# A change to a kernel

A Trainium2 kernel in raw Bass. Each change is traced through the code before it is run; then its result is given, and at the end why.

## The inputs

The reference program's inputs, by name, type and shape:

~~~text
L0_attn_x: float32 [32, 256, 128]
L0_attn_W_in: float32 [128, 512]
L0_attn_b_in: float32 [512]
L0_attn_conv_w: float32 [256, 1, 4]
L0_attn_conv_b: float32 [256]
L0_attn_W_xp: float32 [256, 32]
L0_attn_b_xp: float32 [32]
L0_attn_W_dt: float32 [256, 256]
L0_attn_b_dt: float32 [256]
L0_attn_A_log: float32 [256, 16]
L0_attn_D_skip: float32 [256]
L0_attn_W_out: float32 [256, 128]
L0_attn_b_out: float32 [128]
L0_attn_alpha: float32 [128]
L0_attn_beta: float32 [128]
L0_ffn_Wg: float32 [128, 8]
L0_ffn_W1: float32 [8, 128, 176]
L0_ffn_W2: float32 [8, 128, 176]
L0_ffn_W3: float32 [8, 176, 128]
L0_ffn_Ws1: float32 [128, 352]
L0_ffn_Ws2: float32 [128, 352]
L0_ffn_Ws3: float32 [352, 128]
~~~

## The kernel

This version passes the check below. Parts that the changes do not touch are left out, as marked.

~~~python
import math
from contextlib import ExitStack
import numpy as np
import concourse.bass as bass
from concourse import mybir
def macaron_kernel(nc, x, W_in, b_in, conv_w, conv_b, W_xp, b_xp, W_dt, b_dt, A_log, D_skip, W_out, b_out,
                   alpha, beta, Wg, W1, W2, W3, Ws1, Ws2, Ws3, out):
    F32, BF16, U32 = mybir.dt.float32, mybir.dt.bfloat16, mybir.dt.uint32
    ALU, ACT = mybir.AluOpType, mybir.ActivationFunctionType
    BATCH, LEN, C = x.shape
    E, _, H = W1.shape
    HS = Ws1.shape[1]
    DI = W_in.shape[1] // 2
    NS = A_log.shape[1]
    TAPS = conv_w.shape[2]
    P = 128
    NSEQ = 2
    TG = NSEQ * LEN
    TILES = TG // P
    G = BATCH // NSEQ
    HALVES = DI // P
    EH = E * H
    NCHUNK = -(-(EH + HS) // P)
    ECHUNK = EH // P
    LAST = EH + HS - (NCHUNK - 1) * P
    SLOTS = 2 * NS
    DI_TG = HALVES * TG
    PAD = TAPS - 1
    LN_EPS, STD_EPS = 1e-5, 1e-6
    PARTS = 3
    KP = 32 * PARTS
    ORDER = list(range(ECHUNK, NCHUNK)) + list(range(ECHUNK))
    def rows(j):
        return LAST if j == NCHUNK - 1 else P
    PLAN = {
# ... lines 36 to 43 left out
    DECAYS = {0: 2, 4: 4, 8: 6, 12: 8, 16: 10, 20: 12, 22: 14}
    MISC_ENTRY = ["xT0", "logits0", "wT0"]
    MISC_LEAD = ["yT0", "xT2", "in0", "in1", "in2", "in3", "dt0", "dt1", "xproj", "bcT"]
    MISC_TAIL = ["outproj", "outT", "xT1", "logits1", "wT1", "yT1"]
    def enters(k):
        return not isinstance(k, int) or 0 <= k + 2 < G
    def lead(k):
        return not isinstance(k, int) or 0 <= k + 1 < G
    def scans(k):
        return not isinstance(k, int) or 0 <= k < G
    def tail(k):
        return not isinstance(k, int) or k >= 1
    def misc_list(k):
        names = (enters(k) * MISC_ENTRY) + (lead(k) * MISC_LEAD) + (tail(k) * MISC_TAIL)
        return [n for s in range(SLOTS) for n in PLAN.get(s, []) if n in names]
    def before(k, names_of):
        if isinstance(k, int):
            return sum(len(names_of(i)) for i in range(-2, k))
        return sum(len(names_of(i)) for i in range(-2, 1)) + (k - 1) * len(names_of(1))
    def turn(k, name):
        return before(k, misc_list) + misc_list(k).index(name) + 1
    def turn_last(k, name):
        after = misc_list(k - 1 if isinstance(k, int) else 0)
        return before(k, misc_list) - (len(after) - 1 - after.index(name))
    def ffn_no(k, f):
        if isinstance(k, int) and k < 1:
            return k + 1
        if isinstance(k, int) and k >= G - 1:
            return 2 * (G - 1) + (k - (G - 1))
        return 2 * k + f
    def route_no(k, step):
        return ffn_no(k, 1) if step.endswith("1") else ffn_no(k + 1, 0)
    def fcount(k, f, per, n):
        return ffn_no(k, f) * per + n
    def f_parity(k, f):
        return ffn_no(k, f) % 2 if isinstance(k, int) else f
    def up_unit(k, slot):
        if UP0 <= slot < UP0 + NCHUNK and lead(k):
            return 0, slot - UP0
        if UP1 <= slot < UP1 + NCHUNK and tail(k):
            return 1, slot - UP1
        return None
    def gate_unit(k, slot):
        return up_unit(k, slot - 1) if slot else None
    def back_unit(k, slot):
        return up_unit(k, slot - 2) if slot > 1 else None
    def iterations(engine, body):
        body(-2, 0)
        body(-1, 1)
        body(0, 0)
        with engine.Fori(1, G - 3, 2) as k:
            body(k, 1)
            body(k + 1, 0)
        for k in range(G - 3, G + 1):
            body(k, k % 2)
    ctx = ExitStack()
    with ctx:
        def sb(name, shape, dt=F32):
            return ctx.enter_context(nc.sbuf_tensor(name, shape, dt))
        def pb(name, shape=(P, TG)):
            return ctx.enter_context(nc.psum_tensor(name, list(shape), F32))
        def sem(name):
            return ctx.enter_context(nc.semaphore(name))
        XS = 4
        xres = sb("xres", [P, XS, TILES, C])
# ... lines 109 to 130 left out
        sel_w = sb("sel_w", [KP, ECHUNK, P], BF16)
        pow_mhalf = sb("pow_mhalf", [P, TILES])
        pow_half = sb("pow_half", [P, TILES])
        euler = sb("euler", [P, TILES])
        lanes = sb("lanes", [P, TILES * 2, E])
        carrier = sb("carrier", [P, 1])
        bnst = sb("bnst", [P, 4, TILES, 6])
        mv = [sb(f"mv{f}", [P, TILES, 2]) for f in range(2)]
        mv1 = sb("mvx", [P, 2, TILES, 2])
        rstd1 = sb("rstdx", [P, 2, TILES])
        mvr = sb("mvr", [P, TILES, 2])
        varp = sb("varp", [P, 4, TILES])
        rstd = [sb(f"rstd{f}", [P, TILES]) for f in range(2)]
        stdr = sb("stdr", [P, 3, TILES])
        xn = [sb(f"xn{f}", [P, TILES, C]) for f in range(3)]
        xnT = [sb(f"xnT{f}", [P, TG]) for f in range(3)]
        logit = sb("logit", [P, TILES, E])
        top = sb("top", [P, TILES, 8])
        topi = sb("topi", [P, TILES, 8], U32)
        topf = sb("topf", [P, TILES, 2])
        drop = sb("drop", [P, TILES])
# ... lines 152 to 161 left out
        NSILU = 4
# ... lines 163 to 179 left out
        NA, NC = 4, 4
# ... lines 181 to 188 left out
        rtok = sb("rtok", [P, TILES, C])
# ... lines 190 to 196 left out
        pads_zero = sem("pads_zero")
        x_loaded = sem("x_loaded")
        x_stored = sem("x_stored")
        misc_full = sem("misc_full")
        misc_taken = sem("misc_taken")
        var_ready = [sem(f"var_ready{i}") for i in range(4)]
        rstd_ready = [sem(f"rstd_ready{i}") for i in range(4)]
        norm_ready = [sem(f"norm_ready{i}") for i in range(3)]
        drop_ready = sem("drop_ready")
        edrop_ready = sem("edrop_ready")
        wparts_ready = sem("wparts_ready")
        h1_full, h2_full, wb_full = sem("h1_full"), sem("h2_full"), sem("wb_full")
        silu_done, mid_done, gate_done, down_done = sem("silu_done"), sem("mid_done"), sem("gate_done"), sem("down_done")
        y_taken = sem("y_taken")
# ... lines 211 to 216 left out
        ln_ready, ln_scaled, ln_shifted = sem("ln_ready"), sem("ln_scaled"), sem("ln_shifted")
        mamba_added = sem("mamba_added")
        dve_stats, dve_route, dve_conv, dve_bc, dve_fin = (sem(n) for n in (
            "dve_stats", "dve_route", "dve_conv", "dve_bc", "dve_fin"))
        class Chain:
            def __init__(self, engine, sem, per, number):
                self.engine, self.sem, self.per, self.at, self.n = engine, sem, per, number * per, 0
            def link(self, ins):
                self.n += 1
                ins.then_inc(self.sem, 1)
                self.engine.wait_ge(self.sem, self.at + self.n)
            def end(self):
                assert self.n == self.per, (self.n, self.per)
        N_CONSTS, N_MADE = 22, 19
        ROUTE_LINKS, FIN_LINKS = 13, 4
        block = ctx.enter_context(nc.Block())
        @block.sync
        def _(sp):
            def load(g, slot):
                sp.dma_start(xres[:, slot, :, :],
                             x[bass.ds(g * NSEQ, NSEQ)].rearrange("b (t p) c -> p (b t) c", p=P)).then_inc(x_loaded, 16)
            def store(g, slot, k):
                sp.wait_ge(misc_taken, turn(k, "yT1"))
                sp.wait_ge(x_loaded, 16 * min(g + XS, G) if isinstance(k, int) else 16 * (g + XS))
                sp.dma_start(out[bass.ds(g * NSEQ, NSEQ)].rearrange("b (t p) c -> p (b t) c", p=P),
                             xres[:, slot, :, :]).then_inc(x_stored, 16)
                sp.wait_ge(x_stored, 16 * (g + 1))
            for g in range(XS):
                load(g, g)
                sp.wait_ge(x_loaded, 16 * (g + 1))
            with sp.Fori(1, G - XS + 1) as k:
                store(k - 1, (k - 1) % XS, k)
                load(k - 1 + XS, (k - 1) % XS)
            for k in range(G - XS + 1, G + 1):
                store(k - 1, (k - 1) % XS, k)
        @block.gpsimd
        def _(pool):
            made = 0
            def made_one(ins):
                nonlocal made
                made += 1
                ins.then_inc(consts_made, 1)
                pool.wait_ge(consts_made, made)
            made_one(nc.gpsimd.memset(ident[:], 0.0))
            made_one(nc.gpsimd.memset(ident_bf[:], 0.0))
            made_one(nc.gpsimd.memset(sel_bc[:], 0.0))
            made_one(nc.gpsimd.memset(sel_w[:], 1.0))
            made_one(nc.gpsimd.memset(pow_mhalf[:], -0.5))
            made_one(nc.gpsimd.memset(pow_half[:], 0.5))
            made_one(nc.gpsimd.memset(euler[:], math.e))
            made_one(nc.gpsimd.iota(lanes[:], [[0, TILES * 2], [1, E]], base=0, channel_multiplier=0,
                                    allow_small_or_imprecise_dtypes=True))
            for m in (ident, ident_bf):
# ... lines 270 to 279 left out
                part = sel_w[32 * q:32 * q + 32, :, :]
                made_one(nc.gpsimd.affine_select(out=part, in_=part, compare_op=ALU.is_ge, fill=0.0, base=H - 1,
                                                 pattern=[[-P, ECHUNK], [-1, P]], channel_multiplier=H))
            def power(dst, src, exponent, ready, done, value):
                pool.wait_ge(ready, value)
                nc.gpsimd.tensor_tensor(dst, src, exponent, ALU.pow).then_inc(done, 1)
            def body(k, odd):
                nxt = 1 - odd
                behind = (k - 1) % XS if tail(k) else 0
                for slot in range(SLOTS):
                    for step in PLAN.get(slot, []):
                        if step == "stats0" and enters(k):
                            power(rstd[0][:], varp[:, 0, :], pow_mhalf[:], var_ready[0], rstd_ready[0], k + 3)
                        elif step == "stats1" and tail(k):
                            power(rstd[1][:], varp[:, 1, :], pow_mhalf[:], var_ready[1], rstd_ready[1], k)
                        elif step == "stats2" and lead(k):
                            power(rstd1[:, 1 - odd, :], varp[:, 2, :], pow_mhalf[:], var_ready[2],
                                  rstd_ready[2], k + 2)
                        elif step == "stats3" and tail(k):
                            power(stdr[:, 0, :], varp[:, 3, :], pow_half[:], var_ready[3], rstd_ready[3], k)
                        elif (step == "route0" and enters(k)) or (step == "route1" and tail(k)):
                            n = route_no(k, step) + 1
                            pool.wait_ge(drop_ready, n)
                            nc.gpsimd.tensor_tensor(edrop[:], euler[:], drop[:], ALU.pow).then_inc(edrop_ready, 1)
                        elif step == "ln_norm" and tail(k):
                            pool.wait_ge(ln_ready, k)
                            nc.gpsimd.tensor_tensor(rtok[:], rtok[:], alpha_b[:].unsqueeze(1).to_broadcast(
                                [P, TILES, C]), ALU.mult).then_inc(ln_scaled, 1)
                            pool.wait_ge(ln_scaled, k)
                            nc.gpsimd.tensor_tensor(rtok[:], rtok[:], beta_b[:].unsqueeze(1).to_broadcast(
                                [P, TILES, C]), ALU.add).then_inc(ln_shifted, 1)
                            pool.wait_ge(ln_shifted, k)
                            nc.gpsimd.tensor_tensor(xres[:, behind, :, :], xres[:, behind, :, :], rtok[:], ALU.add
                                                    ).then_inc(mamba_added, 1)
                    if scans(k) and slot % 2 == 0:
                        s = slot // 2
                        c_all = crow[:, s % NC, :].unsqueeze(1).to_broadcast([P, HALVES, TG])
                        pool.wait_ge(scan_done, NS * k + s + 1)
                        pool.wait_ge(crow_ready, NS * k + s + 1)
                        if s == 0:
                            nc.gpsimd.tensor_tensor(yacc[odd][:], hist[:, s % 2, :, :], c_all, ALU.mult
                                                    ).then_inc(prod_done, 1)
                        else:
                            if s > 2 or not isinstance(k, int) or k > 0:
                                pool.wait_ge(acc_done, (NS - 1) * k + s - 2 + (s == 1))
                            nc.gpsimd.tensor_tensor(prod[:, s % 2, :, :], hist[:, s % 2, :, :], c_all, ALU.mult
                                                    ).then_inc(prod_done, 1)
                        if s > 1:
                            accumulate(k, odd, s - 1)
                        if s == NS - 1:
                            accumulate(k, odd, s)
            def accumulate(k, odd, s):
                pool.wait_ge(prod_done, NS * k + s + 1)
                if s > 1:
                    pool.wait_ge(acc_done, (NS - 1) * k + s - 1)
                nc.gpsimd.tensor_tensor(yacc[odd][:], yacc[odd][:], prod[:, s % 2, :, :], ALU.add
                                        ).then_inc(acc_done, 1)
            iterations(pool, body)
        @block.scalar
        def _(act):
            n_const = 0
            def const(dst, src):
                nonlocal n_const
                n_const += 1
                act.dma_start(dst, src).then_inc(consts_loaded, 16)
# ... lines 345 to 367 left out
            assert n_const == N_CONSTS, n_const
            act.wait_ge(consts_loaded, 16 * n_const)
            nc.scalar.activation(a_exp[:], a_log[:], ACT.Exp).then_inc(a_exped, 1)
            act.wait_ge(a_ready, 1)
            act.wait_ge(pads_zero, 5)
            def take(k, name):
                act.wait_ge(misc_full, turn(k, name))
            def decays(g, par, states):
                for s in states:
                    if s >= NA or not isinstance(g, int) or g > 0:
                        act.wait_ge(scan_done, NS * g + s - NA + 1)
                    if s == 0:
                        act.wait_ge(delta_ready, g + 1)
                    for half in range(HALVES):
                        d = delta[par][:, half, :].rearrange("p (b t) -> p b t", b=NSEQ)
                        ins = nc.scalar.activation(decay[:, s % NA, half, :, 1:LEN], d[:, :, 1:LEN], ACT.Exp,
                                                   scale=a_neg[:, half, s:s + 1])
                    ins.then_inc(decay_ready, 1)
            def copy_c(g, s):
                act.wait_ge(c_full, NS * g + s + 1)
                if s >= NC or not isinstance(g, int) or g > 0:
                    act.wait_ge(prod_done, NS * g + s - NC + 1)
                nc.scalar.activation(crow[:, s % NC, :], ps_bc[:], ACT.Copy).then_inc(crow_ready, 1)
            def body(k, odd):
                nxt = 1 - odd
                for slot in range(SLOTS):
                    if slot == SLOTS - 2 and lead(k):
                        copy_c(k + 1, 0)
                    elif slot % 2 == 0 and scans(k) and slot < SLOTS - 2:
                        copy_c(k, slot // 2 + 1)
                    if "dt1" in PLAN.get(slot - 1, []) and lead(k):
                        act.wait_ge(softplus_chain, (HALVES + 1) * (k + 2))
                        nc.scalar.activation(dtmp[:], dtmp[:], ACT.Ln, bias=1.0).then_inc(logterm_ready, 1)
                    u = up_unit(k, slot)
                    if u is not None:
                        f, pos = u
                        r = rows(ORDER[pos])
                        n = fcount(k, f, NCHUNK, pos)
                        act.wait_ge(h1_full, n + 1)
                        if not isinstance(n, int) or n >= NSILU:
                            act.wait_ge(gate_done, n - NSILU + 1)
                        place = (pos + NCHUNK * f_parity(k, f)) % NSILU
                        nc.scalar.activation(silu[0:r, place, :], ps_h1[pos % 2][0:r, :],
                                             ACT.Silu).then_inc(silu_done, 1)
                    for step in PLAN.get(slot, []):
                        if step == "xT0" and enters(k) or step == "xT1" and tail(k) or step == "xT2" and lead(k):
                            take(k, step)
                            nc.scalar.activation(xnT[int(step[2])][:], ps_m[:], ACT.Copy).then_inc(misc_taken, 1)
                        elif step == "wT0" and enters(k) or step == "wT1" and tail(k):
                            take(k, step)
                            nc.scalar.activation(wT[int(step[2])][:], ps_m[0:KP, 0:TG // 2].bitcast(BF16),
                                                 ACT.Copy).then_inc(misc_taken, 1)
# ... lines 420 to 423 left out
                        elif step == "yT0" and lead(k) or step == "yT1" and tail(k):
                            f = int(step[2])
                            act.wait_ge(down_done, fcount(k, f, NCHUNK, NCHUNK))
                            nc.scalar.activation(yT[f][:], ps_y[:], ACT.Copy).then_inc(y_taken, 1)
                        elif step == "outproj" and tail(k):
                            take(k, step)
                            nc.scalar.activation(oT[:], ps_m[:], ACT.Identity,
                                                 bias=b_out_c[:, 0:1]).then_inc(misc_taken, 1)
                        elif step in ("in0", "in1") and lead(k):
                            half = int(step[2])
                            take(k, step)
                            nc.scalar.activation(xin[:, half, :, PAD:PAD + LEN],
                                                 ps_m[:].rearrange("p (b t) -> p b t", b=NSEQ), ACT.Identity,
                                                 bias=b_in_c[:, half:half + 1]).then_inc(misc_taken, 1)
                        elif step in ("in2", "in3") and lead(k):
                            half = int(step[2]) - HALVES
# ... lines 440 to 443 left out
                        elif step in ("conv0b", "conv1b") and lead(k):
                            half = int(step[4])
                            act.wait_ge(conv_ready, HALVES * (k + 1) + half + 1)
                            nc.scalar.activation(xconv[nxt][:, half, :],
                                                 conv[:, half, :, :].rearrange("p b t -> p (b t)"), ACT.Silu,
                                                 bias=conv_b_c[:, half:half + 1]).then_inc(xconv_ready, 1)
                        elif step in ("dt0", "dt1") and lead(k):
                            half = int(step[2])
                            take(k, step)
                            nc.scalar.activation(dtmp[:, half, :], ps_m[:], ACT.Abs,
                                                 bias=b_dt_c[:, half:half + 1]).then_inc(softplus_chain, 1)
                            nc.scalar.activation(dpre[:, half, :], ps_m[:], ACT.Identity,
                                                 bias=b_dt_c[:, half:half + 1]).then_inc(misc_taken, 1)
                            if half == HALVES - 1:
                                act.wait_ge(softplus_chain, (HALVES + 1) * (k + 2) - 1)
                                nc.scalar.activation(dtmp[:], dtmp[:], ACT.Exp, scale=-1.0
                                                     ).then_inc(softplus_chain, 1)
# ... lines 461 to 466 left out
        def _(dve):
            nc.vector.memset(xin[:, :, :, 0:PAD], 0.0).then_inc(pads_zero, 1)
            nc.vector.memset(decay[:, :, :, :, 0:1], 0.0).then_inc(pads_zero, 1)
            nc.vector.memset(wparts[:], 0.0).then_inc(pads_zero, 1)
            nc.vector.memset(bcparts[:], 0.0).then_inc(pads_zero, 1)
            dve.wait_ge(a_exped, 1)
            nc.vector.tensor_scalar(a_neg[:], a_exp[:], -1.0, None, ALU.mult).then_inc(a_ready, 1)
            nc.vector.memset(mid[:], 0.0).then_inc(pads_zero, 1)
            dve.wait_ge(consts_loaded, 16 * N_CONSTS)
            dve.wait_ge(consts_made, N_MADE)
            dve.wait_ge(pads_zero, 5)
            def plain_wait():
                dve.wait_ge(pads_zero, 5)
            def statistics(src, which, agg, number, scale, shift):
                chain = Chain(dve, dve_stats, 2, number)
                for t in range(TILES):
                    ins = nc.vector.bn_stats(bnst[:, which, t, :], src[:, t, :])
                chain.link(ins)
                nc.vector.memset(carrier[:], 0.0)
                for t in range(TILES):
                    ins = nc.vector.bn_aggr(agg[:, t, :], bnst[:, which, t, :])
                chain.link(ins)
                chain.end()
                nc.vector.tensor_scalar(varp[:, which, :], agg[:, :, 1], scale, shift, ALU.mult, ALU.add
                                        ).then_inc(var_ready[which], 1)
            STATS = {"stats0": 0, "stats1": 1, "stats2": 2, "stats3": 3}
            def stats_list(k):
                there = {"stats0": enters(k), "stats1": tail(k), "stats2": lead(k), "stats3": tail(k)}
                return [STATS[n] for s in range(SLOTS) for n in PLAN.get(s, []) if there.get(n)]
            def stats_no(k, which):
                return before(k, stats_list) + stats_list(k).index(which)
            def normalise(dst, src, agg, inv):
                for t in range(TILES):
                    ins = nc.vector.tensor_scalar(dst[:, t, :], src[:, t, :], agg[:, t, 0:1], inv[:, t:t + 1],
                                                  ALU.subtract, ALU.mult)
                return ins
            def split(chain, whole, rem, rem2, parts, width):
                hi, md, lo = (parts[:, :, 32 * q:32 * q + width] for q in range(PARTS))
                chain.link(nc.vector.tensor_copy(hi, whole))
                chain.link(nc.vector.tensor_tensor(rem, whole, hi, ALU.subtract))
                chain.link(nc.vector.tensor_copy(md, rem))
                chain.link(nc.vector.tensor_tensor(rem2, rem, md, ALU.subtract))
                return nc.vector.tensor_copy(lo, rem2)
            route_chain = fin_chain = conv_chain = conv_last = None
            def input_term(g, par, s):
                dve.wait_ge(b_full, NS * g + s + 1)
                if s == 0:
                    dve.wait_ge(du_ready, g + 1)
                nc.vector.tensor_tensor(dbx[:, s % 2, :, :], du[par][:],
                                        ps_bc[:].unsqueeze(1).to_broadcast([P, HALVES, TG]), ALU.mult
                                        ).then_inc(dbx_done, 1)
            def body(k, odd):
                nonlocal route_chain, fin_chain, conv_chain, conv_last
                nxt = 1 - odd
                entering, ahead, behind = (k + 2) % XS, (k + 1) % XS, (k - 1) % XS if tail(k) else 0
                for slot in range(SLOTS):
                    d = gate_unit(k, slot)
                    if d is not None:
# ... lines 525 to 531 left out
                        if j >= ECHUNK:
                            if not isinstance(n, int) or n >= NSILU:
                                dve.wait_ge(down_done, n - NSILU + 1)
                            nc.vector.tensor_tensor(gated[0:r, place, :], silu[0:r, place, :], ps_h2[pos % 2][0:r, :],
                                                    ALU.mult).then_inc(gate_done, 1)
                        else:
                            nc.vector.tensor_tensor(mid[:, pos % 2, :], silu[:, place, :], ps_h2[pos % 2][:], ALU.mult
# ... lines 539 to 544 left out
                    if scans(k) and slot % 2 == 0:
# ... lines 546 to 550 left out
                        nc.vector.tensor_tensor_scan(hist[:, s % 2, :, :].rearrange("p h t -> p (h t)"),
                                                     decay[:, s % NA, :, :, :].rearrange("p h b t -> p (h b t)"),
                                                     dbx[:, s % 2, :, :].rearrange("p h t -> p (h t)"), 0.0,
                                                     ALU.mult, ALU.add).then_inc(scan_done, 1)
                    if d is not None and j < ECHUNK:
                        dve.wait_ge(mid_done, fcount(k, f, ECHUNK, pos - (NCHUNK - ECHUNK) + 1))
# ... lines 557 to 561 left out
                    for step in PLAN.get(slot, []):
                        if step == "stats0" and enters(k):
                            plain_wait()
                            dve.wait_ge(x_loaded, 16 * (k + 3))
                            statistics(xres[:, entering, :, :], 0, mv[0], stats_no(k, 0), 1.0, LN_EPS)
                        elif step == "stats1" and tail(k):
                            plain_wait()
                            dve.wait_ge(mamba_added, k)
                            statistics(xres[:, behind, :, :], 1, mv[1], stats_no(k, 1), 1.0, LN_EPS)
                        elif step == "stats2" and lead(k):
                            plain_wait()
                            dve.wait_ge(misc_taken, turn(k, "yT0"))
                            statistics(xres[:, ahead, :, :], 2, mv1[:, nxt, :, :], stats_no(k, 2), 1.0, LN_EPS)
                        elif step == "norm0" and enters(k):
                            dve.wait_ge(rstd_ready[0], k + 3)
                            normalise(xn[0], xres[:, entering, :, :], mv[0], rstd[0]).then_inc(norm_ready[0], 1)
                        elif step == "norm1" and tail(k):
                            dve.wait_ge(rstd_ready[1], k)
                            normalise(xn[1], xres[:, behind, :, :], mv[1], rstd[1]).then_inc(norm_ready[1], 1)
                        elif step == "norm2" and lead(k):
                            dve.wait_ge(rstd_ready[2], k + 2)
                            normalise(xn[2], xres[:, ahead, :, :], mv1[:, nxt, :, :], rstd1[:, nxt, :]
                                      ).then_inc(norm_ready[2], 1)
                        elif step == "route0" and enters(k) or step == "route1" and tail(k):
                            f = int(step[5])
                            dve.wait_ge(misc_full, turn(k, f"logits{f}"))
                            nc.vector.tensor_copy(logit[:], ps_m[:, 0:TILES * E].rearrange("p (t e) -> p t e", e=E)
                                                  ).then_inc(misc_taken, 1)
                            plain_wait()
                            dve.wait_ge(misc_taken, turn(k, f"logits{f}"))
                            chain = Chain(dve, dve_route, ROUTE_LINKS, route_no(k, step))
                            for t in range(TILES):
                                ins = nc.vector.max(top[:, t, :], logit[:, t, :])
                            chain.link(ins)
                            nc.vector.tensor_tensor(drop[:], top[:, :, 1], top[:, :, 0], ALU.subtract
                                                    ).then_inc(drop_ready, 1)
                            for t in range(TILES):
                                ins = nc.vector.max_index(topi[:, t, :], top[:, t, :], logit[:, t, :])
                            chain.link(ins)
# ... lines 601 to 606 left out
                        elif step == "weights0" and enters(k) or step == "weights1" and tail(k):
                            f = int(step[7])
                            chain = route_chain
                            dve.wait_ge(edrop_ready, route_no(k, step) + 1)
                            chain.link(nc.vector.tensor_scalar(den[:], edrop[:], 1.0, None, ALU.add))
                            chain.link(nc.vector.reciprocal(prob[:, :, 0], den[:]))
# ... lines 613 to 637 left out
                        elif step in ("conv0b", "conv1b") and lead(k):
# ... lines 639 to 645 left out
                            conv_chain.end()
                            conv_last.then_inc(conv_ready, 1)
                        elif step == "delta" and lead(k):
                            dve.wait_ge(logterm_ready, k + 2)
# ... lines 650 to 664 left out
                        elif step == "gate_y" and tail(k):
# ... lines 666 to 670 left out
                                                                     ALU.mult, ALU.add)
                            chain.link(ins)
                            nc.vector.tensor_tensor(yg[:], yg[:], zs[nxt][:], ALU.mult).then_inc(yg_ready, 1)
                            fin_chain = chain
                        elif step == "x1n" and tail(k):
                            fin_chain.link(normalise(rtok, xres[:, behind, :, :], mv1[:, nxt, :, :],
                                                     rstd1[:, nxt, :]))
                        elif step == "resid" and tail(k):
                            dve.wait_ge(misc_full, turn(k, "outT"))
                            r2 = rtok[:].rearrange("p t c -> p (t c)")
                            nc.vector.tensor_tensor(r2, r2, ps_m[:], ALU.add).then_inc(misc_taken, 1)
                        elif step == "stats3" and tail(k):
                            plain_wait()
                            dve.wait_ge(misc_taken, turn(k, "outT"))
                            statistics(rtok, 3, mvr, stats_no(k, 3), C / (C - 1), 0.0)
                        elif step == "ln_norm" and tail(k):
                            chain = fin_chain
                            dve.wait_ge(rstd_ready[3], k)
                            chain.link(nc.vector.tensor_scalar(stdr[:, 1, :], stdr[:, 0, :], STD_EPS, None, ALU.add))
                            chain.link(nc.vector.reciprocal(stdr[:, 2, :], stdr[:, 1, :]))
                            chain.end()
                            normalise(rtok, rtok, mvr, stdr[:, 2, :]).then_inc(ln_ready, 1)
            iterations(dve, body)
        @block.tensor
        def _(pe):
            pe.wait_ge(consts_loaded, 16 * N_CONSTS)
            pe.wait_ge(consts_made, N_MADE)
            def claim(k, name):
                n = turn(k, name) - 1
                if not isinstance(n, int) or n > 0:
                    pe.wait_ge(misc_taken, n)
            def to_rows(src, width, idn, dst):
                for t in range(TILES):
                    ins = nc.tensor.transpose(dst[0:width, t * P:(t + 1) * P], src[:, t, :] if len(src.shape) == 3
                                              else src[:, t * P:(t + 1) * P], idn[:])
                return ins
            def row_c(g, par, s):
                if s or not isinstance(g, int) or g > 0:
                    pe.wait_ge(dbx_done, NS * g + s)
                nc.tensor.matmul(ps_bc[:], sel_bc[:, NS + s, :], bcT[par][:], start=True, stop=True
                                 ).then_inc(c_full, 1)
            def row_b(g, par, s):
                pe.wait_ge(crow_ready, NS * g + s + 1)
                nc.tensor.matmul(ps_bc[:], sel_bc[:, s, :], bcT[par][:], start=True, stop=True).then_inc(b_full, 1)
            def body(k, odd):
                nxt = 1 - odd
                for slot in range(SLOTS):
# ... lines 718 to 819 left out
_INS = ["x", "W_in", "b_in", "conv_w", "conv_b", "W_xp", "b_xp", "W_dt", "b_dt", "A_log", "D_skip", "W_out", "b_out",
        "alpha", "beta"]
_FFN = ["Wg", "W1", "W2", "W3", "Ws1", "Ws2", "Ws3"]
def kernel(**inputs):
# ... lines 824 to 827 left out
    for name in [f"L0_attn_{n}" for n in _INS] + [f"L0_ffn_{n}" for n in _FFN]:
        a = np.ascontiguousarray(inputs[name])
        arrays[name] = a
        args.append(nc.dram_tensor(name, a.shape, mybir.dt.from_np(a.dtype), kind="ExternalInput").ap())
    shape = arrays["L0_attn_x"].shape
    out = nc.dram_tensor("out", shape, mybir.dt.float32, kind="ExternalOutput").ap()
# ... lines 834 to 837 left out
~~~

## The check

Each version is built for the chip and then run in the instruction-level simulator with its race detector on. The run must end, and the outputs must be finite and agree with the reference within bounds. A version can fail by a data race, a semaphore race, a deadlock, NaN or inf, wrong values, a read of memory that it has not written, or a refusal by the build. The simulator fills memory that was never written with NaN and refuses most reads of bytes that still belong to an earlier tile.

## Change 1, to the kernel above

~~~diff
--- before.py
+++ after.py
@@ -131,6 +131,10 @@
         sel_w = sb("sel_w", [KP, ECHUNK, P], BF16)
         pow_mhalf = sb("pow_mhalf", [P, TILES])
         pow_half = sb("pow_half", [P, TILES])
+        pow_mone = sb("pow_mone", [P, TILES])
+        ln_eps = sb("ln_eps", [P, TILES])
+        std_eps = sb("std_eps", [P, TILES])
+        unbias = sb("unbias", [P, TILES])
         euler = sb("euler", [P, TILES])
         lanes = sb("lanes", [P, TILES * 2, E])
         carrier = sb("carrier", [P, 1])
@@ -140,6 +144,10 @@
         rstd1 = sb("rstdx", [P, 2, TILES])
         mvr = sb("mvr", [P, TILES, 2])
         varp = sb("varp", [P, 4, TILES])
+        nmean = sb("nmean", [P, 4, TILES])
+        nbias = [sb(f"nbias{f}", [P, TILES]) for f in range(2)]
+        nbias1 = sb("nbiasx", [P, 2, TILES])
+        nbiasr = sb("nbiasr", [P, TILES])
         rstd = [sb(f"rstd{f}", [P, TILES]) for f in range(2)]
         stdr = sb("stdr", [P, 3, TILES])
         xn = [sb(f"xn{f}", [P, TILES, C]) for f in range(3)]
@@ -199,11 +207,14 @@
         x_stored = sem("x_stored")
         misc_full = sem("misc_full")
         misc_taken = sem("misc_taken")
-        var_ready = [sem(f"var_ready{i}") for i in range(4)]
-        rstd_ready = [sem(f"rstd_ready{i}") for i in range(4)]
+        mv_ready = [sem(f"mv_ready{i}") for i in range(4)]
+        nbias_ready = [sem(f"nbias_ready{i}") for i in range(4)]
         norm_ready = [sem(f"norm_ready{i}") for i in range(3)]
+        top_ready = sem("top_ready")
         drop_ready = sem("drop_ready")
         edrop_ready = sem("edrop_ready")
+        pool_norm = sem("pool_norm")
+        x1n_ready = sem("x1n_ready")
         wparts_ready = sem("wparts_ready")
         h1_full, h2_full, wb_full = sem("h1_full"), sem("h2_full"), sem("wb_full")
         silu_done, mid_done, gate_done, down_done = sem("silu_done"), sem("mid_done"), sem("gate_done"), sem("down_done")
@@ -227,8 +238,9 @@
                 self.engine.wait_ge(self.sem, self.at + self.n)
             def end(self):
                 assert self.n == self.per, (self.n, self.per)
-        N_CONSTS, N_MADE = 22, 19
-        ROUTE_LINKS, FIN_LINKS = 13, 4
+        N_CONSTS, N_MADE = 22, 23
+        ROUTE_LINKS, FIN_LINKS = 12, 1
+        NORM_LINKS = (3, 3, 3, 5)
         block = ctx.enter_context(nc.Block())
         @block.sync
         def _(sp):
@@ -263,6 +275,10 @@
             made_one(nc.gpsimd.memset(sel_w[:], 1.0))
             made_one(nc.gpsimd.memset(pow_mhalf[:], -0.5))
             made_one(nc.gpsimd.memset(pow_half[:], 0.5))
+            made_one(nc.gpsimd.memset(pow_mone[:], -1.0))
+            made_one(nc.gpsimd.memset(ln_eps[:], LN_EPS))
+            made_one(nc.gpsimd.memset(std_eps[:], STD_EPS))
+            made_one(nc.gpsimd.memset(unbias[:], C / (C - 1)))
             made_one(nc.gpsimd.memset(euler[:], math.e))
             made_one(nc.gpsimd.iota(lanes[:], [[0, TILES * 2], [1, E]], base=0, channel_multiplier=0,
                                     allow_small_or_imprecise_dtypes=True))
@@ -280,25 +296,52 @@
                 part = sel_w[32 * q:32 * q + 32, :, :]
                 made_one(nc.gpsimd.affine_select(out=part, in_=part, compare_op=ALU.is_ge, fill=0.0, base=H - 1,
                                                  pattern=[[-P, ECHUNK], [-1, P]], channel_multiplier=H))
-            def power(dst, src, exponent, ready, done, value):
-                pool.wait_ge(ready, value)
-                nc.gpsimd.tensor_tensor(dst, src, exponent, ALU.pow).then_inc(done, 1)
+            NORMS = {"stats0": 0, "stats1": 1, "stats2": 2, "stats3": 3}
+            def norms_list(k):
+                there = {"stats0": enters(k), "stats1": tail(k), "stats2": lead(k), "stats3": tail(k)}
+                return [n for s in range(SLOTS) for n in PLAN.get(s, []) if there.get(n)
+                        for _ in range(NORM_LINKS[NORMS[n]])]
+            def norm_at(k, step):
+                return before(k, norms_list) + norms_list(k).index(step)
+            def scale_and_bias(k, step, agg, adjust, inv, bias, ready):
+                which = NORMS[step]
+                var, neg, at = varp[:, which, :], nmean[:, which, :], norm_at(k, step)
+                pool.wait_ge(mv_ready[which], ready)
+                nc.gpsimd.tensor_tensor(var, agg[:, :, 1], adjust[:], ALU.add if which < 3 else ALU.mult
+                                        ).then_inc(pool_norm, 1)
+                nc.gpsimd.tensor_tensor(neg, agg[:, :, 0], pow_mone[:], ALU.mult).then_inc(pool_norm, 1)
+                pool.wait_ge(pool_norm, at + 2)
+                if which < 3:
+                    nc.gpsimd.tensor_tensor(inv, var, pow_mhalf[:], ALU.pow).then_inc(pool_norm, 1)
+                    pool.wait_ge(pool_norm, at + 3)
+                else:
+                    nc.gpsimd.tensor_tensor(stdr[:, 0, :], var, pow_half[:], ALU.pow).then_inc(pool_norm, 1)
+                    pool.wait_ge(pool_norm, at + 3)
+                    nc.gpsimd.tensor_tensor(stdr[:, 1, :], stdr[:, 0, :], std_eps[:], ALU.add
+                                            ).then_inc(pool_norm, 1)
+                    pool.wait_ge(pool_norm, at + 4)
+                    nc.gpsimd.tensor_tensor(inv, stdr[:, 1, :], pow_mone[:], ALU.pow).then_inc(pool_norm, 1)
+                    pool.wait_ge(pool_norm, at + 5)
+                nc.gpsimd.tensor_tensor(bias, neg, inv, ALU.mult).then_inc(nbias_ready[which], 1)
             def body(k, odd):
                 nxt = 1 - odd
                 behind = (k - 1) % XS if tail(k) else 0
                 for slot in range(SLOTS):
                     for step in PLAN.get(slot, []):
                         if step == "stats0" and enters(k):
-                            power(rstd[0][:], varp[:, 0, :], pow_mhalf[:], var_ready[0], rstd_ready[0], k + 3)
+                            scale_and_bias(k, step, mv[0], ln_eps, rstd[0][:], nbias[0][:], k + 3)
                         elif step == "stats1" and tail(k):
-                            power(rstd[1][:], varp[:, 1, :], pow_mhalf[:], var_ready[1], rstd_ready[1], k)
+                            scale_and_bias(k, step, mv[1], ln_eps, rstd[1][:], nbias[1][:], k)
                         elif step == "stats2" and lead(k):
-                            power(rstd1[:, 1 - odd, :], varp[:, 2, :], pow_mhalf[:], var_ready[2],
-                                  rstd_ready[2], k + 2)
+                            scale_and_bias(k, step, mv1[:, nxt, :, :], ln_eps, rstd1[:, nxt, :],
+                                           nbias1[:, nxt, :], k + 2)
                         elif step == "stats3" and tail(k):
-                            power(stdr[:, 0, :], varp[:, 3, :], pow_half[:], var_ready[3], rstd_ready[3], k)
+                            scale_and_bias(k, step, mvr, unbias, stdr[:, 2, :], nbiasr[:], k)
                         elif (step == "route0" and enters(k)) or (step == "route1" and tail(k)):
                             n = route_no(k, step) + 1
+                            pool.wait_ge(top_ready, n)
+                            nc.gpsimd.tensor_tensor(drop[:], top[:, :, 1], top[:, :, 0], ALU.subtract
+                                                    ).then_inc(drop_ready, 1)
                             pool.wait_ge(drop_ready, n)
                             nc.gpsimd.tensor_tensor(edrop[:], euler[:], drop[:], ALU.pow).then_inc(edrop_ready, 1)
                         elif step == "ln_norm" and tail(k):
@@ -372,6 +415,13 @@
             act.wait_ge(pads_zero, 5)
             def take(k, name):
                 act.wait_ge(misc_full, turn(k, name))
+            def plain_wait():
+                act.wait_ge(pads_zero, 5)
+            def normalise(dst, src, bias, inv):
+                for t in range(TILES):
+                    ins = nc.scalar.activation(dst[:, t, :], src[:, t, :], ACT.Identity, bias=bias[:, t:t + 1],
+                                               scale=inv[:, t:t + 1])
+                return ins
             def decays(g, par, states):
                 for s in states:
                     if s >= NA or not isinstance(g, int) or g > 0:
@@ -390,6 +440,7 @@
                 nc.scalar.activation(crow[:, s % NC, :], ps_bc[:], ACT.Copy).then_inc(crow_ready, 1)
             def body(k, odd):
                 nxt = 1 - odd
+                entering, ahead, behind = (k + 2) % XS, (k + 1) % XS, (k - 1) % XS if tail(k) else 0
                 for slot in range(SLOTS):
                     if slot == SLOTS - 2 and lead(k):
                         copy_c(k + 1, 0)
@@ -413,6 +464,29 @@
                         if step == "xT0" and enters(k) or step == "xT1" and tail(k) or step == "xT2" and lead(k):
                             take(k, step)
                             nc.scalar.activation(xnT[int(step[2])][:], ps_m[:], ACT.Copy).then_inc(misc_taken, 1)
+                        elif step == "norm0" and enters(k):
+                            plain_wait()
+                            act.wait_ge(nbias_ready[0], k + 3)
+                            normalise(xn[0], xres[:, entering, :, :], nbias[0], rstd[0]).then_inc(norm_ready[0], 1)
+                        elif step == "norm1" and tail(k):
+                            plain_wait()
+                            act.wait_ge(nbias_ready[1], k)
+                            normalise(xn[1], xres[:, behind, :, :], nbias[1], rstd[1]).then_inc(norm_ready[1], 1)
+                        elif step == "norm2" and lead(k):
+                            plain_wait()
+                            act.wait_ge(nbias_ready[2], k + 2)
+                            normalise(xn[2], xres[:, ahead, :, :], nbias1[:, nxt, :], rstd1[:, nxt, :]
+                                      ).then_inc(norm_ready[2], 1)
+                        elif step == "x1n" and tail(k):
+                            plain_wait()
+                            act.wait_ge(nbias_ready[2], k)
+                            if not isinstance(k, int) or k > 1:
+                                act.wait_ge(mamba_added, k - 1)
+                            normalise(rtok, xres[:, behind, :, :], nbias1[:, nxt, :], rstd1[:, nxt, :]
+                                      ).then_inc(x1n_ready, 1)
+                        elif step == "ln_norm" and tail(k):
+                            act.wait_ge(nbias_ready[3], k)
+                            normalise(rtok, rtok, nbiasr, stdr[:, 2, :]).then_inc(ln_ready, 1)
                         elif step == "wT0" and enters(k) or step == "wT1" and tail(k):
                             take(k, step)
                             nc.scalar.activation(wT[int(step[2])][:], ps_m[0:KP, 0:TG // 2].bitcast(BF16),
@@ -477,29 +551,22 @@
             dve.wait_ge(pads_zero, 5)
             def plain_wait():
                 dve.wait_ge(pads_zero, 5)
-            def statistics(src, which, agg, number, scale, shift):
-                chain = Chain(dve, dve_stats, 2, number)
+            def statistics(src, which, agg, number):
+                chain = Chain(dve, dve_stats, 1, number)
                 for t in range(TILES):
                     ins = nc.vector.bn_stats(bnst[:, which, t, :], src[:, t, :])
                 chain.link(ins)
+                chain.end()
                 nc.vector.memset(carrier[:], 0.0)
                 for t in range(TILES):
                     ins = nc.vector.bn_aggr(agg[:, t, :], bnst[:, which, t, :])
-                chain.link(ins)
-                chain.end()
-                nc.vector.tensor_scalar(varp[:, which, :], agg[:, :, 1], scale, shift, ALU.mult, ALU.add
-                                        ).then_inc(var_ready[which], 1)
+                ins.then_inc(mv_ready[which], 1)
             STATS = {"stats0": 0, "stats1": 1, "stats2": 2, "stats3": 3}
             def stats_list(k):
                 there = {"stats0": enters(k), "stats1": tail(k), "stats2": lead(k), "stats3": tail(k)}
                 return [STATS[n] for s in range(SLOTS) for n in PLAN.get(s, []) if there.get(n)]
             def stats_no(k, which):
                 return before(k, stats_list) + stats_list(k).index(which)
-            def normalise(dst, src, agg, inv):
-                for t in range(TILES):
-                    ins = nc.vector.tensor_scalar(dst[:, t, :], src[:, t, :], agg[:, t, 0:1], inv[:, t:t + 1],
-                                                  ALU.subtract, ALU.mult)
-                return ins
             def split(chain, whole, rem, rem2, parts, width):
                 hi, md, lo = (parts[:, :, 32 * q:32 * q + width] for q in range(PARTS))
                 chain.link(nc.vector.tensor_copy(hi, whole))
@@ -507,7 +574,7 @@
                 chain.link(nc.vector.tensor_copy(md, rem))
                 chain.link(nc.vector.tensor_tensor(rem2, rem, md, ALU.subtract))
                 return nc.vector.tensor_copy(lo, rem2)
-            route_chain = fin_chain = conv_chain = conv_last = None
+            route_chain = conv_chain = conv_last = None
             def input_term(g, par, s):
                 dve.wait_ge(b_full, NS * g + s + 1)
                 if s == 0:
@@ -516,7 +583,7 @@
                                         ps_bc[:].unsqueeze(1).to_broadcast([P, HALVES, TG]), ALU.mult
                                         ).then_inc(dbx_done, 1)
             def body(k, odd):
-                nonlocal route_chain, fin_chain, conv_chain, conv_last
+                nonlocal route_chain, conv_chain, conv_last
                 nxt = 1 - odd
                 entering, ahead, behind = (k + 2) % XS, (k + 1) % XS, (k - 1) % XS if tail(k) else 0
                 for slot in range(SLOTS):
@@ -563,25 +630,15 @@
                         if step == "stats0" and enters(k):
                             plain_wait()
                             dve.wait_ge(x_loaded, 16 * (k + 3))
-                            statistics(xres[:, entering, :, :], 0, mv[0], stats_no(k, 0), 1.0, LN_EPS)
+                            statistics(xres[:, entering, :, :], 0, mv[0], stats_no(k, 0))
                         elif step == "stats1" and tail(k):
                             plain_wait()
                             dve.wait_ge(mamba_added, k)
-                            statistics(xres[:, behind, :, :], 1, mv[1], stats_no(k, 1), 1.0, LN_EPS)
+                            statistics(xres[:, behind, :, :], 1, mv[1], stats_no(k, 1))
                         elif step == "stats2" and lead(k):
                             plain_wait()
                             dve.wait_ge(misc_taken, turn(k, "yT0"))
-                            statistics(xres[:, ahead, :, :], 2, mv1[:, nxt, :, :], stats_no(k, 2), 1.0, LN_EPS)
-                        elif step == "norm0" and enters(k):
-                            dve.wait_ge(rstd_ready[0], k + 3)
-                            normalise(xn[0], xres[:, entering, :, :], mv[0], rstd[0]).then_inc(norm_ready[0], 1)
-                        elif step == "norm1" and tail(k):
-                            dve.wait_ge(rstd_ready[1], k)
-                            normalise(xn[1], xres[:, behind, :, :], mv[1], rstd[1]).then_inc(norm_ready[1], 1)
-                        elif step == "norm2" and lead(k):
-                            dve.wait_ge(rstd_ready[2], k + 2)
-                            normalise(xn[2], xres[:, ahead, :, :], mv1[:, nxt, :, :], rstd1[:, nxt, :]
-                                      ).then_inc(norm_ready[2], 1)
+                            statistics(xres[:, ahead, :, :], 2, mv1[:, nxt, :, :], stats_no(k, 2))
                         elif step == "route0" and enters(k) or step == "route1" and tail(k):
                             f = int(step[5])
                             dve.wait_ge(misc_full, turn(k, f"logits{f}"))
@@ -592,9 +649,9 @@
                             chain = Chain(dve, dve_route, ROUTE_LINKS, route_no(k, step))
                             for t in range(TILES):
                                 ins = nc.vector.max(top[:, t, :], logit[:, t, :])
-                            chain.link(ins)
-                            nc.vector.tensor_tensor(drop[:], top[:, :, 1], top[:, :, 0], ALU.subtract
-                                                    ).then_inc(drop_ready, 1)
+                            ins.then_inc(top_ready, 1)
+                            dve.wait_ge(top_ready, route_no(k, step) + 1)
+                            nc.vector.memset(carrier[:], 0.0)
                             for t in range(TILES):
                                 ins = nc.vector.max_index(topi[:, t, :], top[:, t, :], logit[:, t, :])
                             chain.link(ins)
@@ -671,25 +728,16 @@
                                                                      ALU.mult, ALU.add)
                             chain.link(ins)
                             nc.vector.tensor_tensor(yg[:], yg[:], zs[nxt][:], ALU.mult).then_inc(yg_ready, 1)
-                            fin_chain = chain
-                        elif step == "x1n" and tail(k):
-                            fin_chain.link(normalise(rtok, xres[:, behind, :, :], mv1[:, nxt, :, :],
-                                                     rstd1[:, nxt, :]))
+                            chain.end()
                         elif step == "resid" and tail(k):
+                            dve.wait_ge(x1n_ready, k)
                             dve.wait_ge(misc_full, turn(k, "outT"))
                             r2 = rtok[:].rearrange("p t c -> p (t c)")
                             nc.vector.tensor_tensor(r2, r2, ps_m[:], ALU.add).then_inc(misc_taken, 1)
                         elif step == "stats3" and tail(k):
                             plain_wait()
                             dve.wait_ge(misc_taken, turn(k, "outT"))
-                            statistics(rtok, 3, mvr, stats_no(k, 3), C / (C - 1), 0.0)
-                        elif step == "ln_norm" and tail(k):
-                            chain = fin_chain
-                            dve.wait_ge(rstd_ready[3], k)
-                            chain.link(nc.vector.tensor_scalar(stdr[:, 1, :], stdr[:, 0, :], STD_EPS, None, ALU.add))
-                            chain.link(nc.vector.reciprocal(stdr[:, 2, :], stdr[:, 1, :]))
-                            chain.end()
-                            normalise(rtok, rtok, mvr, stdr[:, 2, :]).then_inc(ln_ready, 1)
+                            statistics(rtok, 3, mvr, stats_no(k, 3))
             iterations(dve, body)
         @block.tensor
         def _(pe):
~~~

### Trace

1. Inventory, in diff order.
- SBUF constants `pow_mone`, `ln_eps`, `std_eps`, `unbias`, each [P, TILES].
- SBUF `nmean`, `nbias`, `nbias1`, `nbiasr`.
- Semaphores: `var_ready`/`rstd_ready` become `mv_ready`/`nbias_ready`; `top_ready`, `pool_norm`, `x1n_ready` are new.
- `N_MADE` 23, `ROUTE_LINKS` 12, `FIN_LINKS` 1, `NORM_LINKS` (3,3,3,5).
- Pool: four memsets; `power` becomes `scale_and_bias`; the `drop` subtraction arrives.
- ACT: `norm0/1/2`, `x1n` and `ln_norm` arrive, with slot indices of `xres`.
- DVE: `statistics` loses one link and the `varp` write; normalisation leaves; route and final chains shrink; `resid` gains a wait.

2. Constant counts. Four added `made_one` calls give 19 + 4 = 23. Route loses only the link after `max`: 13 - 1 = 12. The final chain had one link at `gate_y`, one at `x1n` and two at `ln_norm`, total 4; one remains, before the new `chain.end()`. Statistics has one link and per 1.

3. `pool_norm` values. For which < 3 the increments are var, neg, inv: 3. For which 3 they are var, neg, sqrt, add, reciprocal: 5. `norms_list` repeats each name that many times and `.index(step)` gives its first position. If the names of one iteration were ordered stats3, stats1, the bases would be 0 and 5 plus `before`. In the Fori, `before` gives the sum over -2..0 plus (k-1)·14; with k = 1 the middle term is 0, and at k = G-3 the integer form gives the same sum. One engine alone increments and waits, and each threshold needs every increment up to it. Counts agree.

4. Are Pool's dependent operations ordered? The Trainium skill's GPSIMD page warns that consecutive Pool instructions are no barrier between cores. Here var and neg touch disjoint buffers; `pool.wait_ge(pool_norm, at + 2)` precedes `pow`, and at + 3 or at + 5 precedes `nc.gpsimd.tensor_tensor(bias, neg, inv, ALU.mult)`. ACT waits only on `nbias_ready`, but that operation was issued after the wait on inv, so both scale and bias are covered.

5. Thresholds on ACT. `norm0` waits k + 3: at k = -2 this is 1, the first. `norm1` waits k, first 1 at k = 1. `norm2` waits k + 2, which is 1 at k = -1. `x1n` at k reads group k-1, normalised statistics of iteration k-2, whose count is (k-2)+2 = k. `ln_norm` waits k. At k = G the `x1n` value is G, produced at k = G-2, where `lead` is 0 ≤ G-1 < G. These close.

6. Formula. The old form is (x - mean)·rstd; the new is x·rstd + (-mean·rstd). Adding `ln_eps` equals scale 1.0 plus LN_EPS; `unbias` multiplies by C/(C-1); then root, + STD_EPS, power -1. All are fp32, and Identity with per-partition scale and bias is a legal ACTIVATE. Rounding differs slightly; the router logits could flip only at a near tie.

7. Operands. `mv[0]`, `mvr` are handles and `mv1[:, nxt, :, :]` is an access pattern; `agg[:, :, 1]` works on each. `nbias[0]` is [P, TILES], so `bias[:, t:t + 1]` is [P, 1]. No new Pool operand lies in PSUM. ACT defines `entering`, `ahead`, `behind` itself; at k = -2 they are 0, 3, 0.

8. Removed DVE waits: `rstd_ready` 0 to 3, the link after `bn_aggr`, and the final chain's links at `x1n` and `ln_norm`. Can `bn_aggr` overwrite `mv[0]` while Pool reads the former one? Pool's reads precede `nbias_ready[0]`, then ACT `norm0`, the transposes, `xT0`, the logits matmul, and DVE `dve.wait_ge(misc_full, turn(k, f"logits{f}"))` within that iteration. The same path closes `mv[1]`. For `mvr`: `ln_ready`, `mamba_added`, then `stats1` waits `mamba_added` k before the next `stats3`. `mv1` alternates. `nmean` reads by the bias operation are covered by the same paths before the next `mv_ready` for indices 0, 1 and 3; `nmean[:, 2, :]` does not alternate, but ACT's `norm2` and then its `xT2` copy come before the `misc_taken` wait of the next `stats2`.

9. `rtok` changes hands. `x1n` on ACT writes it; the last reader is Pool's residual add of k-1, and `act.wait_ge(mamba_added, k - 1)` covers it; at k = 1 there is none. DVE `resid` waits `x1n_ready` k. `stats3` waits `misc_taken` for outT. ACT `ln_norm` follows `nbias_ready[3]`, itself after `bn_aggr`, which followed the linked `bn_stats` reads. Pool then waits `ln_ready`. Every handover has a wait.

10. `xres` reads moved to ACT. `norm0` data came through SP, DVE's `x_loaded` wait, Pool, ACT. The later residual write of that slot depends on FFN output derived from `xn[0]`. `x1n`'s read precedes Pool's add through `x1n_ready`, `resid`, `stats3`, `ln_norm`. For `xn[f]`, ACT's own `take` of xT follows PE's transposes before the next write.

11. `rstd1[:, nxt]` and `nbias1[:, nxt]`: both `x1n` at k (group k-1) and `stats2` at k (group k+1) use index nxt. Can Pool overwrite before ACT reads? In the old code DVE did both steps in order, and correct values need `x1n` earlier in PLAN. Now Pool's write follows DVE `stats2`. If `resid` is also earlier than `stats2`, its `x1n_ready` wait closes it; otherwise ACT's `yT0` copy, standing after `x1n`, closes it through `turn(k, "yT0")`. PLAN's lines are left out, so the slots cannot be confirmed; no printed line shows the unsafe order.

12. Route. Pool waits `top_ready` n, writes `drop`, waits `drop_ready`, computes `edrop`. DVE increments `top_ready` on the last `max` and waits for it itself before `max_index`. The next `max` follows the `edrop_ready` wait at `weights`, so Pool's read of `top` is over.

13. `bnst` and `carrier`. The next `bn_stats` on `bnst[:, which]` comes an iteration later, after the loops of step 8. Carrier memsets are separated by later DVE links, and the Trainium skill's PSUM page states the VectorE queue is strict FIFO.

14. Deadlock? ACT `norm0` waits Pool's `stats0` work, which waits DVE's. Pool needs `crow_ready` for state s at slot 2s; ACT issues `copy_c` for it at slot 2s-2 (state 0 at the preceding SLOTS-2). DVE `resid` waits ACT `x1n`, which needs only iterations k-2 and k-1. All printed dependencies point to the same slot or earlier; parts of `body` are left out.

15. Weighing. No count or printed wait fails. The riskiest new access is ACT's `x1n` read of `rstd1`/`nbias1` at index nxt, closed by `dve.wait_ge(x1n_ready, k)` if `resid` precedes `stats2`, which rests on unprinted slots. A pass is expected, with a data race as the remaining risk.

Verdict before the run: it passes the check (chance of passing: 77 in 100).

### Result

The version passed the check. It also gave the right result on a Trainium2 chip.

## Why change 1 passed

A near version deadlocked:

~~~text
DeadlockException: Deadlock detected!
simulate(): machine quiescent with 17 timeline(s) still parked — deadlock:
  core 0 I-117: parked on SemWait { wait: SyncWait { sync_type: semaphore, id: 108, ant_name: Some("misc_taken"), wait_mode: sem_ge_imm, wait_value: Some(304), wait_reg: None }, receive_overhead_ns: 0 }
  core 0 I-1280: parked on SemWait { wait: SyncWait { sync_type: semaphore, id: 112, ant_name: Some("mv_ready3"), wait_mode: sem_ge_imm, wait_value: Some(16), wait_reg: None }, receive_overhead_ns: 35 }
[cut]
~~~

From that version to this one (the hunks that bear on the fault; 8 others are left out):

~~~diff
--- before.py
+++ after.py
@@ -457,15 +466,19 @@
                             nc.scalar.activation(xnT[int(step[2])][:], ps_m[:], ACT.Copy).then_inc(misc_taken, 1)
                         elif step == "norm0" and enters(k):
+                            plain_wait()
                             act.wait_ge(nbias_ready[0], k + 3)
                             normalise(xn[0], xres[:, entering, :, :], nbias[0], rstd[0]).then_inc(norm_ready[0], 1)
                         elif step == "norm1" and tail(k):
+                            plain_wait()
                             act.wait_ge(nbias_ready[1], k)
                             normalise(xn[1], xres[:, behind, :, :], nbias[1], rstd[1]).then_inc(norm_ready[1], 1)
                         elif step == "norm2" and lead(k):
+                            plain_wait()
                             act.wait_ge(nbias_ready[2], k + 2)
                             normalise(xn[2], xres[:, ahead, :, :], nbias1[:, nxt, :], rstd1[:, nxt, :]
                                       ).then_inc(norm_ready[2], 1)
                         elif step == "x1n" and tail(k):
-                            act.wait_ge(nbias_ready[2], k + 1)
+                            plain_wait()
+                            act.wait_ge(nbias_ready[2], k)
                             if not isinstance(k, int) or k > 1:
                                 act.wait_ge(mamba_added, k - 1)
~~~

The easiest place to break is the count ACT waits for in `x1n`. The printed code decides it. `stats2` runs only where `lead(k)` holds, so from k = -1 to k = G-2, and increments `nbias_ready[2]` G times in all, reaching k + 2 in iteration k. `x1n` at k handles group k-1, whose statistics came from iteration k-2, so the needed count is k. At k = G it waits for G, exactly the last increment.

The near version had `act.wait_ge(nbias_ready[2], k + 1)`. Up to k = G-1 that value arrives, because iteration k-1 supplies it. At k = G it asks for G + 1, which nothing supplies. ACT stops before `x1n_ready`, DVE's `resid` waits for that, and `stats3` never raises `mv_ready[3]`.

The message fits: `mv_ready3` is awaited at 16, which is Pool's `stats3` wait at k = G, so G = 16. `misc_taken` at 304 is the kernel's total: 3 + 13 + 13 + 13·19 + 16 + 6 + 6. Its waiter is likely the last `store`. The ACT wait itself is not in the printed part of the message. The added `plain_wait` lines do not alter these counts; the other hunks between the two versions are not printed.

The trace in hindsight. The forecast was right. Step 5 decided it: it gave the `x1n` threshold as k, traced it to iteration k-2, and checked k = G against `lead` at G-2. That is the very count the near version missed; step 14 repeats the dependence on k-2 and k-1. Step 11 rested on the left-out PLAN lines for the order of `x1n`, `resid` and `stats2`. Steps 8 and 14 also leaned on slot order or body lines that are not printed. The pass with the race detector on shows no race over `rstd1` and `nbias1` in the simulated run, and the chip gave the right result.

To carry over. When a step moves to another engine and gains a semaphore wait in a software pipeline, compare its threshold at the last iteration with the total of increments, since the producer's guard (here `lead`) may have ended earlier than the consumer's (`tail`).
